# Attention pipeline: PSUM bank rotation for the norm transposes, and the query high/low split issued one half at a time

A Trainium2 kernel in raw Bass, reviewed for correctness before it was run.

## The reference

~~~python
import numpy as np
import jax
import jax.numpy as jnp
def _softmax(x, axis=-1):
    return jax.nn.softmax(x, axis=axis)
def _gelu(x):
    return jax.nn.gelu(x, approximate=True)
def _silu(x):
    return jax.nn.silu(x)
def _sigmoid(x):
    return jax.nn.sigmoid(x)
def _layernorm(x, axis=-1, eps=1e-05):
    m = jnp.mean(x, axis=axis, keepdims=True)
    v = jnp.var(x, axis=axis, keepdims=True)
    return (x - m) / jnp.sqrt(v + eps)
def _scatter_add(tgt, idx, src, axis=0):
    return tgt.at[idx].add(src)
def _segment_sum(src, seg, n):
    return jax.ops.segment_sum(src, seg, n)
kernel_name = 'mk_perceiver_d1_seqx_r2_4ba89f'
def setup_inputs(seed: int=0):
    np.random.seed(seed)
    _w = jnp.asarray
    def _rec_inputs():
        import jax
        import jax.numpy as jnp
        _rk = jax.random.key(seed)
        x = -0.000125 + 0.9999 * jax.random.normal(jax.random.fold_in(_rk, 1), (2, 512, 512), jnp.float32)
        _lenS = 512 - jax.random.randint(jax.random.fold_in(_rk, 7), (2,), 0, max(1, 512 // 4) + 1, jnp.int32)
        _lenS2 = 8192 - jax.random.randint(jax.random.fold_in(_rk, 8), (2,), 0, max(1, 8192 // 4) + 1, jnp.int32)
        _ctx_1024P = jax.random.normal(jax.random.fold_in(_rk, 11), (2, 16, 512), jnp.float32)
        _ctx_1024c = jax.random.dirichlet(jax.random.fold_in(_rk, 511), 0.3 * jnp.ones((16,), jnp.float32), (2, 8192))
        _ctx_1024t = jnp.einsum('bsk,bkd->bsd', _ctx_1024c, _ctx_1024P)
        _ctx_1024t = _ctx_1024t * jax.lax.rsqrt(jnp.mean(jnp.square(_ctx_1024t)) + 1e-12) * 0.953939
        ctx_1024 = -1.78809e-06 + 0.0312453 * (_ctx_1024t + 0.3 * jax.random.normal(jax.random.fold_in(_rk, 611), (2, 8192, 512), jnp.float32))
        return (x, ctx_1024)
    x, ctx_1024 = _rec_inputs()
    def _L0_xattn_setup():
        import jax, jax.numpy as jnp
        import numpy as np
        E, T, H, F = (16, 1024, 512, 2048)
        key = jax.random.key(seed)
        kx, k1, k2, k3 = jax.random.split(key, 4)
        s = 1.0 / np.sqrt(H)
        return {'x': jax.random.normal(kx, (E, T, H), dtype=jnp.float32), 'w1': jax.random.normal(k1, (E, F, H), dtype=jnp.float32) * s, 'v1': jax.random.normal(k2, (E, F, H), dtype=jnp.float32) * s, 'w2': jax.random.normal(k3, (E, F, H), dtype=jnp.float32) * s}
    _L0_xattn_all = _L0_xattn_setup()
    _L0_xattn_in = {k: v for k, v in _L0_xattn_all.items() if k in ()}
    del _L0_xattn_all
    def _L0_attn_setup():
        import jax, jax.numpy as jnp
        import numpy as np
        DIM = 512
        DIM_HEAD = 64
        HEADS = 8
        INNER = DIM_HEAD * HEADS
        SCALE = DIM_HEAD ** (-0.5)
        COS_SCALE = 1.0
        def layer_norm(x, w, b, eps=1e-05):
            mu = jnp.mean(x, axis=-1, keepdims=True)
            var = jnp.var(x, axis=-1, keepdims=True)
            return (x - mu) * jax.lax.rsqrt(var + eps) * w + b
        key = jax.random.key(seed)
        ks = jax.random.split(key, 6)
        x = jax.random.normal(ks[0], (4, 1024, DIM), dtype=jnp.float32)
        Wq = jax.random.normal(ks[1], (DIM, INNER), dtype=jnp.float32) * DIM ** (-0.5)
        Wkv = jax.random.normal(ks[2], (DIM, 2 * DIM_HEAD), dtype=jnp.float32) * DIM ** (-0.5)
        Wo = jax.random.normal(ks[3], (INNER, DIM), dtype=jnp.float32) * INNER ** (-0.5)
        norm_w = jnp.ones((DIM,), jnp.float32)
        norm_b = jnp.zeros((DIM,), jnp.float32)
        out_norm_w = jnp.ones((DIM,), jnp.float32)
        out_norm_b = jnp.zeros((DIM,), jnp.float32)
        return {'x': x, 'Wq': Wq, 'Wkv': Wkv, 'Wo': Wo, 'norm_w': norm_w, 'norm_b': norm_b, 'out_norm_w': out_norm_w, 'out_norm_b': out_norm_b}
    _L0_attn_all = _L0_attn_setup()
    _L0_attn_in = {k: v for k, v in _L0_attn_all.items() if k in ('Wq', 'Wkv', 'Wo', 'norm_w', 'norm_b', 'out_norm_w', 'out_norm_b')}
    del _L0_attn_all
    def _L0_ffn_setup():
        import jax, jax.numpy as jnp
        import numpy as np
        JITTER_EPS = 0.01
        NEG_INF = -jnp.inf
        def sparsemixer_eval(scores, jitter_eps):
            m1 = jnp.max(scores, axis=-1, keepdims=True)
            ind1 = jnp.argmax(scores, axis=-1)
            factor1 = jnp.maximum(jnp.abs(scores), m1)
            mask1 = jax.lax.stop_gradient((m1 - scores) / factor1 > 2.0 * jitter_eps)
            gates1 = jax.nn.softmax(jnp.where(mask1, NEG_INF, scores), axis=-1)
            mult1 = jnp.take_along_axis(gates1, ind1[:, None], axis=-1)[:, 0]
            E = scores.shape[-1]
            onehot1 = ind1[:, None] == jnp.arange(E)[None, :]
            masked_scores = jnp.where(onehot1, NEG_INF, scores)
            m2 = jnp.max(masked_scores, axis=-1, keepdims=True)
            ind2 = jnp.argmax(masked_scores, axis=-1)
            factor2 = jnp.maximum(jnp.abs(scores), m2)
            mask2 = jax.lax.stop_gradient((m2 - scores) / factor2 > 2.0 * jitter_eps)
            gates2 = jax.nn.softmax(jnp.where(mask2, NEG_INF, masked_scores), axis=-1)
            mult2 = jnp.take_along_axis(gates2, ind2[:, None], axis=-1)[:, 0]
            multiplier = jnp.stack([mult1, mult2], axis=-1)
            selected = jnp.stack([ind1, ind2], axis=-1)
            return (multiplier, selected)
        key = jax.random.key(seed)
        k0, k1, k2, k3, k4 = jax.random.split(key, 5)
        B, S, H, F, E = (2, 512, 512, 1024, 8)
        scale = 0.02
        return {'hidden_states': jax.random.normal(k0, (B, S, H), dtype=jnp.float32), 'router_w': jax.random.normal(k1, (E, H), dtype=jnp.float32) * scale, 'w_gate': jax.random.normal(k2, (E, F, H), dtype=jnp.float32) * scale, 'w_up': jax.random.normal(k3, (E, F, H), dtype=jnp.float32) * scale, 'w_down': jax.random.normal(k4, (E, H, F), dtype=jnp.float32) * scale}
    _L0_ffn_all = _L0_ffn_setup()
    _L0_ffn_in = {k: v for k, v in _L0_ffn_all.items() if k in ('router_w', 'w_gate', 'w_up', 'w_down')}
    del _L0_ffn_all
    return {'x': x, 'ctx_1024': ctx_1024, 'L0_attn_Wq': _L0_attn_in['Wq'], 'L0_attn_Wkv': _L0_attn_in['Wkv'], 'L0_attn_Wo': _L0_attn_in['Wo'], 'L0_attn_norm_w': _L0_attn_in['norm_w'], 'L0_attn_norm_b': _L0_attn_in['norm_b'], 'L0_attn_out_norm_w': _L0_attn_in['out_norm_w'], 'L0_attn_out_norm_b': _L0_attn_in['out_norm_b'], 'L0_ffn_router_w': _L0_ffn_in['router_w'], 'L0_ffn_w_gate': _L0_ffn_in['w_gate'], 'L0_ffn_w_up': _L0_ffn_in['w_up'], 'L0_ffn_w_down': _L0_ffn_in['w_down']}
def reference(x, ctx_1024, L0_attn_Wq, L0_attn_Wkv, L0_attn_Wo, L0_attn_norm_w, L0_attn_norm_b, L0_attn_out_norm_w, L0_attn_out_norm_b, L0_ffn_router_w, L0_ffn_w_gate, L0_ffn_w_up, L0_ffn_w_down):
    import jax
    import jax.numpy as jnp
    def _L0_xattn_ref(x, w1, v1, w2):
        import jax, jax.numpy as jnp
        import numpy as np
        E, T, H, F = (16, 1024, 512, 2048)
        x1 = jnp.einsum('eth,efh->etf', x, w1)
        x2 = jnp.einsum('eth,efh->etf', x, v1)
        h = jax.nn.gelu(x1, approximate=True) * x2
        return jnp.einsum('etf,efh->eth', h, w2)
    def _L0_attn_ref(x, Wq, Wkv, Wo, norm_w, norm_b, out_norm_w, out_norm_b):
        import jax, jax.numpy as jnp
        import numpy as np
        DIM = 512
        DIM_HEAD = 64
        HEADS = 8
        INNER = DIM_HEAD * HEADS
        SCALE = DIM_HEAD ** (-0.5)
        COS_SCALE = 1.0
        def layer_norm(x, w, b, eps=1e-05):
            mu = jnp.mean(x, axis=-1, keepdims=True)
            var = jnp.var(x, axis=-1, keepdims=True)
            return (x - mu) * jax.lax.rsqrt(var + eps) * w + b
        b, n, _ = x.shape
        xn = layer_norm(x, norm_w, norm_b)
        q = xn @ Wq
        kv = xn @ Wkv
        k, v = (kv[..., :DIM_HEAD], kv[..., DIM_HEAD:])
        q = q.reshape(b, n, HEADS, DIM_HEAD).transpose(0, 2, 1, 3) * SCALE
        sim = jnp.einsum('bhid,bjd->bhij', q, k) * COS_SCALE
        attn = jax.nn.softmax(sim.astype(jnp.float32), axis=-1).astype(sim.dtype)
        out = jnp.einsum('bhij,bjd->bhid', attn, v)
        out = out.transpose(0, 2, 1, 3).reshape(b, n, INNER)
        out = out @ Wo
        return layer_norm(out, out_norm_w, out_norm_b)
    def _L0_ffn_ref(hidden_states, router_w, w_gate, w_up, w_down):
        import jax, jax.numpy as jnp
        import numpy as np
        JITTER_EPS = 0.01
        NEG_INF = -jnp.inf
        def sparsemixer_eval(scores, jitter_eps):
            m1 = jnp.max(scores, axis=-1, keepdims=True)
            ind1 = jnp.argmax(scores, axis=-1)
            factor1 = jnp.maximum(jnp.abs(scores), m1)
            mask1 = jax.lax.stop_gradient((m1 - scores) / factor1 > 2.0 * jitter_eps)
            gates1 = jax.nn.softmax(jnp.where(mask1, NEG_INF, scores), axis=-1)
            mult1 = jnp.take_along_axis(gates1, ind1[:, None], axis=-1)[:, 0]
            E = scores.shape[-1]
            onehot1 = ind1[:, None] == jnp.arange(E)[None, :]
            masked_scores = jnp.where(onehot1, NEG_INF, scores)
            m2 = jnp.max(masked_scores, axis=-1, keepdims=True)
            ind2 = jnp.argmax(masked_scores, axis=-1)
            factor2 = jnp.maximum(jnp.abs(scores), m2)
            mask2 = jax.lax.stop_gradient((m2 - scores) / factor2 > 2.0 * jitter_eps)
            gates2 = jax.nn.softmax(jnp.where(mask2, NEG_INF, masked_scores), axis=-1)
            mult2 = jnp.take_along_axis(gates2, ind2[:, None], axis=-1)[:, 0]
            multiplier = jnp.stack([mult1, mult2], axis=-1)
            selected = jnp.stack([ind1, ind2], axis=-1)
            return (multiplier, selected)
        B, S, H = hidden_states.shape
        E = router_w.shape[0]
        x = hidden_states.reshape(-1, H)
        T = x.shape[0]
        logits = x @ router_w.T
        routing_weights, selected = sparsemixer_eval(logits, JITTER_EPS)
        tok = jnp.arange(T)
        dense_w = jnp.zeros((T, E), dtype=x.dtype)
        dense_w = dense_w.at[tok, selected[:, 0]].add(routing_weights[:, 0])
        dense_w = dense_w.at[tok, selected[:, 1]].add(routing_weights[:, 1])
        out = jnp.zeros_like(x)
        for e in range(E):
            h = jax.nn.silu(x @ w_gate[e].T) * (x @ w_up[e].T)
            out = out + dense_w[:, e:e + 1] * (h @ w_down[e].T)
        return out.reshape(B, S, H)
    x = x + _L0_xattn_ref(_layernorm(x, axis=-1), ctx_1024, ctx_1024, ctx_1024)
    x = x + _L0_attn_ref(_layernorm(x, axis=-1), L0_attn_Wq, L0_attn_Wkv, L0_attn_Wo, L0_attn_norm_w, L0_attn_norm_b, L0_attn_out_norm_w, L0_attn_out_norm_b)
    x = x + _L0_ffn_ref(_layernorm(x, axis=-1), L0_ffn_router_w, L0_ffn_w_gate, L0_ffn_w_up, L0_ffn_w_down)
    return x
_drawn_inputs = setup_inputs
def setup_inputs(seed=0):
    import zlib
    import numpy as np
    out = dict(_drawn_inputs(seed))
    spreads = {'L0_attn_norm_w': (1.0, 0.6),
     'L0_attn_norm_b': (0.0, 0.8),
     'L0_attn_out_norm_w': (1.0, 0.6),
     'L0_attn_out_norm_b': (0.0, 0.8)}
    factors = {'L0_attn_Wq': 8.0,
     'L0_ffn_router_w': 8.0,
     'L0_ffn_w_gate': 8.0,
     'L0_ffn_w_up': 8.0,
     'L0_ffn_w_down': 8.0}
    for name, (base, spread) in spreads.items():
        noise = np.random.default_rng([zlib.crc32(name.encode()), seed]).standard_normal(out[name].shape)
        drawn = base * np.exp(spread * noise) if base else spread * noise
        out[name] = jnp.asarray(drawn.astype(out[name].dtype))
    for name, factor in factors.items():
        out[name] = (out[name] * factor).astype(out[name].dtype)
    return out
~~~

## The kernel before

This version passed the check below.

Parts that the change does not touch are left out, as marked.

~~~python
from contextlib import ExitStack
import concourse.bass as bass
from concourse import mybir
F32 = mybir.dt.float32
F32R = mybir.dt.float32r
ALU = mybir.AluOpType
ACT = mybir.ActivationFunctionType
AX_X = mybir.AxisListType.X
P = 128
EPS = 1e-5
JITTER = 2.0 * 0.01
LOWEST = -3.0e38
def build(nc, x, ctxN_in, ctxT_in, Wq, Wkv, Wo, norm_w, norm_b, out_norm_w, out_norm_b, routerT, gate_upT, downT, out):
    B, S, D = x.shape
    L = ctxN_in.shape[1]
    E, NF = gate_upT.shape[:2]
    DH = Wkv.shape[1] // 2
    HEADS = Wq.shape[1] // DH
    SCALE = float(DH) ** -0.5
    KD = D // P
    NT = B * S // P
    TB = NT // B
    NC = L // P
    T = B * S
    PAIRS = HEADS // 2
    UNITS = HEADS * TB
    assert B == 2 and D == 512 and S == 512 and DH == 64 and KD == TB and NC % 4 == 0 and NF == 8
    SLOTS = 5
    HEAD_STEPS = 8
    x_dram = x.rearrange("b (t p) d -> p (b t) d", p=P)
    out_dram = out.rearrange("b (t p) d -> p (b t) d", p=P)
    ctxN_pairs = ctxN_in.rearrange("b (j u p) d -> (b j) p u d", u=2, p=P)
    with ExitStack() as top:
        def sem(name):
            return top.enter_context(nc.semaphore(name))
        def sb(scope, name, shape, dt=F32):
            return scope.enter_context(nc.sbuf_tensor(name, shape, dt))
        def split_sb(scope, name, shape):
            return sb(scope, name + "_hi", shape, F32R), sb(scope, name + "_lo", shape, F32R)
        bank = [top.enter_context(nc.psum_tensor(f"bank{i}", [P, 512], F32)) for i in range(8)]
        TURN = bank[0:2]
        X1, ACC = bank[2:4], bank[4:8]
        SIM, HEAD_OUT = bank[2:4] + bank[6:7], bank[4:6]
        K_BANK, V_BANK = (bank[0], bank[7]), (bank[1], bank[6])
        Q_BANK = ((bank[2], bank[4], bank[5], bank[7]), (bank[7], bank[4], bank[5], bank[7]))
        NORM_BANKS = bank[7:8]
        Y_OF = (bank[2:4] + bank[0:2], bank[0:2] + bank[6:8])
        GATE, UP, DOWN_OUT = bank[2:4], bank[4:6], bank[6:8]
        x_res = sb(top, "x_res", [P, NT, D])
        xT_hi, xT_lo = split_sb(top, "xT", [P, KD, T])
        xn = sb(top, "xn", [P, TB, D])
        ident = sb(top, "ident", [P, P])
        rank = sb(top, "rank", [P, E])
        neg_half = sb(top, "neg_half", [P, TB])
        rw_raw = sb(top, "rw_raw", [P, KD, E])
        rw = sb(top, "rw", [P, KD, 2, E], F32R)
        NORMS = ("a", "b", "b2", "c", "y")
        stats = {n: sb(top, f"stats_{n}", [P, NT, 6]) for n in NORMS}
        mv = {n: sb(top, f"mv_{n}", [P, NT, 2]) for n in NORMS}
        var_eps = {n: sb(top, f"var_eps_{n}", [P, NT]) for n in NORMS}
        rstd = {n: sb(top, f"rstd_{n}", [P, NT]) for n in NORMS}
        shift = {n: sb(top, f"shift_{n}", [P, NT]) for n in ("b2", "y")}
        logitT = sb(top, "logitT", [2 * E, T])
        logit2 = sb(top, "logit2", [P, NT, 2 * E])
        logit = sb(top, "logit", [P, NT, E])
        r_gap = sb(top, "r_gap", [P, 2, NT, E])
        r_exp = sb(top, "r_exp", [P, 2, NT, E])
        r_hot = sb(top, "r_hot", [P, 2, NT, E])
        r_keep = sb(top, "r_keep", [P, 2, NT, E])
        r_tmp = [sb(top, f"r_tmp{i}", [P, NT, E]) for i in range(5)]
        r_top = sb(top, "r_top", [P, 2, NT])
        r_red = sb(top, "r_red", [P, 2, NT])
# ... lines 73 to 81 left out
        w1 = ExitStack()
        wkv_raw = sb(w1, "wkv_raw", [P, KD, 2 * DH])
        wq_hi, wq_lo = split_sb(w1, "wq", [P, KD, D])
        wkv_hi, wkv_lo = split_sb(w1, "wkv", [P, KD, 2 * DH])
        w1.close()
        gu_raw = sb(top, "gu_raw", [P, 2, 2, KD, P])
# ... lines 88 to 104 left out
        prob = sb(b_, "prob", [P, SLOTS, S])
        q_o = sb(b_, "q_o", [P, PAIRS, 2, S], F32R)
        kT_hi, kT_lo = split_sb(b_, "kT", [P, S])
        vT = activated[:, 0, :]
        vp_hi, vp_lo = split_sb(b_, "vp", [P, TB, 3, DH])
        neg_max = sb(b_, "neg_max", [P, B * UNITS])
        row_sum = sb(b_, "row_sum", [P, B * UNITS])
        row_inv = sb(b_, "row_inv", [P, B * UNITS])
        b_.close()
        ab.close()
# ... lines 115 to 130 left out
        xT_hi_done = {n: sem(f"xT_{n}_hi") for n in "abc"}
        xT_lo_done = {n: sem(f"xT_{n}_lo") for n in "abc"}
        ctxT_loaded = [sem("ctxT_loaded0"), sem("ctxT_loaded1")]
        ctxN_loaded = [sem("ctxN_loaded0"), sem("ctxN_loaded1")]
# ... lines 135 to 139 left out
        w_hi_done, w_lo_done, pads_zero = sem("w_hi_done"), sem("w_lo_done"), sem("pads_zero")
        proj_done, proj_hi_done, proj_lo_done = sem("proj_done"), sem("proj_hi_done"), sem("proj_lo_done")
        vT_done, v_turned, v_hi_done, v_lo_done = sem("vT_done"), sem("v_turned"), sem("v_hi_done"), sem("v_lo_done")
        sim_done, max_done, exp_done = sem("sim_done"), sem("max_done"), sem("exp_done")
        inv_done, prob_done = sem("inv_done"), sem("prob_done")
        prob_turned, probT_hi_done, probT_lo_done = sem("prob_turned"), sem("probT_hi_done"), sem("probT_lo_done")
        pv_done, oT_hi_done, oT_lo_done = sem("pv_done"), sem("oT_hi_done"), sem("oT_lo_done")
        y_begun, y_done, y_copied, self_added = sem("y_begun"), sem("y_done"), sem("y_copied"), sem("self_added")
        gu_loaded = [sem("gu_loaded0"), sem("gu_loaded1")]
# ... lines 149 to 162 left out
        def tile_cols(t):
            return slice(t * P, (t + 1) * P)
        USES = 1 + PAIRS
        LOS = 2 + 2 * PAIRS
        def split_to(p):
            return 2 + 2 * (p + 1)
        TURN_LAG, SPLIT_LAG = 5, 4
        OUT_LAG = SPLIT_LAG + TB + 2
        PIPE = UNITS + OUT_LAG
# ... lines 172 to 175 left out
        Y_STAT_AT, Y_SHIFT_AT, Y_ADD_AT, C_STAT_AT, C_NORM_AT = 3, 10, 15, 16, 26
        X_BIAS_AT = 22
        TURN_AT = (26, 30)
        Q_AT = {1: 2, 2: 7, 3: 15}
        KV_AT = 36
# ... lines 181 to 183 left out
        ADD_ORDER = (2, 0, 1, 3)
        def q_at(u):
            return [p for p in Q_AT if Q_AT[p] == u]
        def group(n, g):
# ... lines 188 to 192 left out
        NORM_TURN, LOGITS_AT, ROUTE_AT = NF - 1, NF, NF + 1
        CTX_TURN = ({5: (TB, TB + 1), 6: (TB + 2, TB + 3)}, {6: (0, 1), 7: (2, 3)})
# ... lines 195 to 248 left out
        def _(pool):
# ... lines 250 to 256 left out
            def power(n, g):
                pool.wait_ge(norm_var[n], g + 1)
                tiles = slice(group(n, g).start, group(n, g).stop)
                nc.gpsimd.tensor_tensor(rstd[n][:, tiles], var_eps[n][:, tiles], neg_half[:, 0:len(group(n, g))],
                                        ALU.pow).then_inc(norm_rstd[n], 1)
# ... lines 262 to 309 left out
            for b in range(B):
                for u in range(UNITS):
                    v = UNITS * b + u
                    pool.wait_ge(inv_done, v + 1)
                    p = prob[:, v % SLOTS, :]
# ... lines 315 to 328 left out
        def _(act):
            def xT_hi_tile(n, t, banks):
                act.wait_ge(xn_turned[n], t + 1)
                nc.scalar.activation(xT_hi[:, :, tile_cols(t)], quarters(banks[t % len(banks)]), ACT.Copy).then_inc(xT_hi_done[n], 1)
            for t in range(TB):
                xT_hi_tile("a", t, bank)
            def ctxT_hi_step(g, k, landed, first=False):
                act.wait_ge(ctxT_loaded[(k // 2) % 2], landed)
                if not first:
                    act.wait_ge(x1_done, g - 1)
                nc.scalar.activation(ctxT_hi[:, k % 2], ctxT_raw[:, (k // 2) % 2, :, tile_cols(k % 2)],
                                     ACT.Copy).then_inc(ctxT_hi_done, 1)
            def gelu_step(g, k, first=False):
                act.wait_ge(x1_done, g + 1)
# ... lines 343 to 345 left out
            def hid_hi_step(g, k, first=False):
                act.wait_ge(hid_done, g + 1)
                if not first:
                    act.wait_ge(cross_done, g - 1)
                nc.scalar.activation(hidT_hi[:, k % 2, :], hid[:, k % 2, :], ACT.Copy).then_inc(hidT_hi_done, 1)
            def weight_hi(k):
                if k == 0:
                    act.wait_ge(w_loaded, 48)
                raw, hi = ((w_raw, wq_hi), (wo_raw, wo_hi))[k // KD]
                c = k % KD
                nc.scalar.activation(hi[:, c, :], raw[:, c, :], ACT.Copy).then_inc(w_hi_done, 1)
                if k == 2 * KD - 1:
                    nc.scalar.activation(wkv_hi[:], wkv_raw[:], ACT.Copy).then_inc(w_hi_done, 1)
            def cross_step(g, k, landed, ahead2=True, ahead1=True, first=False):
                if ahead2:
# ... lines 361 to 368 left out
            for b in range(B):
                g0 = b * NC
                for k in range(HEAD_STEPS):
                    for t in CTX_TURN[b].get(k, ()):
                        xT_hi_tile("ab"[b], t, TURN)
                    cross_step(g0 + k, k, landed_at(g0 + k + 2), first=(b == 0 and k == 0))
                    if b == 1:
                        weight_hi(k)
                with act.Fori(HEAD_STEPS // 4, NC // 4 - 1) as i:
                    for k in range(4):
                        cross_step(4 * i + (g0 + k), k, 16 * i + landed_at(g0 + k + 2))
                for k in range(NC - 4, NC):
                    last = b == B - 1
                    cross_step(g0 + k, k, landed_at(g0 + k + 2), ahead2=not last or k < NC - 2, ahead1=not last or k < NC - 1)
            def guT_hi_step(m, slot, landed, free=None):
                act.wait_ge(gu_loaded[slot], landed)
                if free is not None:
                    act.wait_ge(up_done, free)
                nc.scalar.activation(guT_hi[:, slot], gu_raw[:, slot], ACT.Copy).then_inc(guT_hi_done, 1)
            def k_hi(b):
                act.wait_ge(proj_done, USES * b + 1)
                ps = K_BANK[b]
                nc.scalar.activation(vT[DH:P, :], ps[DH:P, :], ACT.Copy).then_inc(vT_done, 1)
                for half in (slice(0, DH), slice(DH, P)):
                    nc.scalar.activation(kT_hi[half, :], ps[0:DH, :], ACT.Copy).then_inc(proj_hi_done, 1)
            def v_hi(b):
                act.wait_ge(v_turned, b + 1)
                if b == 1:
                    act.wait_ge(pv_done, HEADS)
                nc.scalar.activation(vp_hi[:, :, 1, :], V_BANK[b][:, 0:TB * DH].rearrange("p (t d) -> p t d", t=TB),
                                     ACT.Copy).then_inc(v_hi_done, 1)
            def q_hi(b, p):
                act.wait_ge(proj_done, USES * b + 2 + p)
                if b == 1:
                    if p < PAIRS - 1:
                        act.wait_ge(y_begun, 1)
                    else:
                        act.wait_ge(y_done, TB)
                for r, half in enumerate((slice(0, DH), slice(DH, P))):
                    nc.scalar.activation(q_o[half, p, r, :], Q_BANK[b][p][half, :], ACT.Copy,
                                         scale=SCALE).then_inc(proj_hi_done, 1)
            def y_copy(b):
                for t in range(TB):
                    act.wait_ge(y_done, TB * b + t + 1)
                    if b == 1:
                        act.wait_ge(self_added, t + 1)
                    nc.scalar.activation(y_sb[:, t, :], Y_OF[b][t][:, :], ACT.Copy).then_inc(y_copied, 1)
            def normalised(n, i, tile, done):
                act.wait_ge(norm_shift[n], 1)
                nc.scalar.activation(tile, tile, ACT.Identity, bias=shift[n][:, i:i + 1],
                                     scale=rstd[n][:, i:i + 1]).then_inc(done, 1)
            k_hi(0)
            q_hi(0, 0)
            v_hi(0)
            for b in range(B):
                if b == 1:
                    q_hi(1, 0)
                    y_copy(0)
                for u in range(PIPE):
                    v = UNITS * b + u
                    if 0 <= u - SPLIT_LAG < UNITS:
                        w, i, h = v - SPLIT_LAG, (u - SPLIT_LAG) % TB, (u - SPLIT_LAG) // TB
                        act.wait_ge(prob_turned, w + 1)
                        if HEADS * b + h >= 2:
                            act.wait_ge(pv_done, HEADS * b + h - 1)
                        nc.scalar.activation(probT_hi[:, h % 2, :, tile_cols(i)], quarters(TURN[w % 2]),
                                             ACT.Copy).then_inc(probT_hi_done, 1)
                    if u < UNITS:
                        act.wait_ge(max_done, v + 1)
                        if v >= SLOTS:
                            act.wait_ge(prob_turned, v - SLOTS + 1)
                        nc.scalar.activation(prob[:, v % SLOTS, :], SIM[u % 3][:, :], ACT.Exp,
                                             bias=neg_max[:, v:v + 1], accum_out=row_sum[:, v:v + 1]).then_inc(exp_done, 1)
                    t = tile_at(u, (B2_SHIFT_AT, Y_SHIFT_AT)[b] + 1, 1)
                    if t is not None and b == 0:
                        normalised("b2", TB + t, xn[:, t, :], b_scaled)
                    elif t is not None:
                        normalised("y", t, y_sb[:, t, :], y_scaled)
                    for p in q_at(u):
                        q_hi(b, p)
                    t = tile_at(u, TURN_AT[b], 2)
                    if t is not None:
                        xT_hi_tile("bc"[b], (TB, 0)[b] + t, NORM_BANKS)
                    p = pair_out(u)
                    if p is not None:
                        act.wait_ge(pv_done, HEADS * b + 2 * p + 2)
                        nc.scalar.activation(q_o[:, p, 0, :], HEAD_OUT[p % 2][:, :], ACT.Copy).then_inc(oT_hi_done, 1)
                    if b == 0 and u == KV_AT:
                        k_hi(1)
                    if b == 0 and u == PIPE - 1:
                        v_hi(1)
                    if b == 1 and u == UNITS:
                        nc.scalar.activation(rw[:, :, 0, :], rw_raw[:], ACT.Copy).then_inc(rw_hi_done, 1)
                        for m in range(2):
                            guT_hi_step(m, m, 16)
            def dnT_hi_step(e, c, landed, first):
                act.wait_ge(down_loaded[(c // 2) % 2], landed)
                if not first:
                    act.wait_ge(down_done, NT * e)
                nc.scalar.activation(dnT_hi[:, c, :], down_raw[:, c % 4, :], ACT.Copy).then_inc(dnT_hi_done, 1)
            def silu_step(n, v, first):
                act.wait_ge(gate_done, v + 1)
                if not first:
                    act.wait_ge(act_done, v - 1)
                nc.scalar.activation(activated[:, n % 2, :], GATE[n % 2][:, :], ACT.Silu).then_inc(silu_done, 1)
            def hT_hi_step(c, s, n, v):
                act.wait_ge(act_done, v + 1)
                nc.scalar.activation(hT_hi[:, c, s * S:(s + 1) * S], hid[:, n % 2, :], ACT.Copy).then_inc(hT_hi_done, 1)
            def expert(e, first, last):
                for n, (c, s) in enumerate(hidden_order(first)):
                    v = 2 * NF * e + n
                    k = n - NF if first else n // 2
                    if first and n == NORM_TURN:
                        for t in range(TB, NT):
                            xT_hi_tile("c", t, Y_OF[1])
                    if first:
                        guT_hi_step(n + 2, n % 2, 16 * (n // 2 + 2), n + 1)
# ... lines 486 to 500 left out
        def _(dve):
            V = nc.vector
            def stat_tile(n, src, t):
                V.bn_stats(stats[n][:, t, :], src).then_inc(norm_stat[n], 1)
            def stat_end(n, g):
# ... lines 506 to 509 left out
                dve.wait_ge(norm_stat[n], 2 * tiles.stop)
                tiles = slice(tiles.start, tiles.stop)
                V.tensor_scalar_add(var_eps[n][:, tiles], mv[n][:, tiles, 1], EPS).then_inc(norm_var[n], 1)
            def shift_tiles(n, g):
                dve.wait_ge(norm_rstd[n], g + 1)
                tiles = slice(group(n, g).start, group(n, g).stop)
                V.scalar_tensor_tensor(shift[n][:, tiles], mv[n][:, tiles, 0], -1.0, rstd[n][:, tiles],
                                       ALU.mult, ALU.mult).then_inc(norm_shift[n], 1)
            def norm_tile(n, t, done):
                V.tensor_scalar(xn[:, t % TB, :], x_res[:, t, :], mv[n][:, t, 0:1], rstd[n][:, t:t + 1],
                                ALU.subtract, ALU.mult).then_inc(done, 1)
            def xT_lo_tile(n, t, banks):
                dve.wait_ge(xT_hi_done[n], t + 1)
                V.tensor_tensor(xT_lo[:, :, tile_cols(t)], quarters(banks[t % len(banks)]), f32(xT_hi[:, :, tile_cols(t)]),
                                ALU.subtract).then_inc(xT_lo_done[n], 1)
            def b_first(b, t):
                norm_tile("b", TB * b + t, b_plain)
# ... lines 527 to 545 left out
            for t in range(TB):
                xT_lo_tile("a", t, bank)
            def ctxT_lo_step(g, k):
                dve.wait_ge(ctxT_hi_done, g + 1)
# ... lines 550 to 613 left out
            for b in range(B):
                g0 = b * NC
                if b == 1:
                    dve.wait_ge(cross_done, NC)
                    for t in range(TB):
                        xt = x_res[:, t, :]
                        V.tensor_tensor(xt, ACC[t][:, :], xt, ALU.add).then_inc(cross_added, 1)
                for k in range(HEAD_STEPS):
                    for t in CTX_TURN[b].get(k, ()):
                        xT_lo_tile("ab"[b], t, TURN)
                    cross_step(g0 + k, k, landed_at(g0 + k + 1), first=(b == 0 and k == 0))
                    (a_norm_part, b_norm_part)[b](k)
                with dve.Fori(HEAD_STEPS // 4, NC // 4 - 1) as i:
                    for k in range(4):
                        cross_step(4 * i + (g0 + k), k, 16 * i + landed_at(g0 + k + 1))
                for k in range(NC - 4, NC):
                    last = b == B - 1
                    cross_step(g0 + k, k, landed_at(g0 + k + 1), ahead2=not last or k < NC - 2, ahead1=not last or k < NC - 1)
            def guT_lo_step(m, slot):
                dve.wait_ge(guT_hi_done, m + 1)
                V.tensor_tensor(guT_lo[:, slot], gu_raw[:, slot], f32(guT_hi[:, slot]), ALU.subtract).then_inc(guT_lo_done, 1)
            def k_lo(b):
                dve.wait_ge(proj_hi_done, LOS * b + 2)
                for half in (slice(0, DH), slice(DH, P)):
                    V.tensor_tensor(kT_lo[half, :], K_BANK[b][0:DH, :], f32(kT_hi[0:DH, :]), ALU.subtract).then_inc(proj_lo_done, 1)
            def v_lo(b):
                dve.wait_ge(v_hi_done, b + 1)
                V.tensor_tensor(vp_lo[:, :, 1, :], V_BANK[b][:, 0:TB * DH].rearrange("p (t d) -> p t d", t=TB),
                                f32(vp_hi[:, :, 1, :]), ALU.subtract).then_inc(v_lo_done, 1)
            def q_lo(b, p):
                dve.wait_ge(proj_hi_done, LOS * b + split_to(p))
                for r, (own, other) in enumerate(((slice(0, DH), slice(DH, P)), (slice(DH, P), slice(0, DH)))):
                    V.scalar_tensor_tensor(q_o[other, p, r, :], Q_BANK[b][p][own, :], SCALE, f32(q_o[own, p, r, :]),
                                           ALU.mult, ALU.subtract).then_inc(proj_lo_done, 1)
            k_lo(0)
            q_lo(0, 0)
            v_lo(0)
            def b_behind(u):
                t = tile_at(u, ADD_AT, 1)
                if t is not None:
                    if t == 0:
                        dve.wait_ge(cross_done, B * NC)
                    xt = x_res[:, TB + ADD_ORDER[t], :]
                    V.tensor_tensor(xt, ACC[ADD_ORDER[t]][:, :], xt, ALU.add).then_inc(cross_added, 1)
                t = tile_at(u, B_STAT_AT, 1)
                if t is not None:
                    dve.wait_ge(cross_added, TB + t + 1)
                    stat_tile("b", x_res[:, TB + ADD_ORDER[t], :], TB + ADD_ORDER[t])
                if u == B_STAT_AT + TB:
                    stat_end("b", 1)
                t = tile_at(u, B_FIRST_AT, 1)
                if t is not None:
                    if t == 0:
                        dve.wait_ge(norm_rstd["b"], 2)
                        dve.wait_ge(xn_turned["b"], TB)
                    b_first(1, t)
                t = tile_at(u, B2_STAT_AT, 1)
                if t is not None:
# ... lines 672 to 697 left out
                    stat_tile("c", x_res[:, t, :], t)
                if u == C_STAT_AT + 2 * TB - 1:
                    stat_end("c", 0)
                t = tile_at(u, C_NORM_AT, 2)
                if t is not None:
                    if t == 0:
                        dve.wait_ge(norm_rstd["c"], 1)
                        dve.wait_ge(xn_turned["b"], NT)
                    norm_tile("c", t, xn_ready["c"])
            for b in range(B):
                if b == 1:
                    q_lo(1, 0)
                for u in range(PIPE):
                    v = UNITS * b + u
                    if u < UNITS:
                        dve.wait_ge(sim_done, v + 1)
                        V.tensor_reduce(neg_max[:, v:v + 1], SIM[u % 3][:, :], AX_X, ALU.max, negate=True).then_inc(max_done, 1)
                    if 0 <= u - 1 < UNITS:
                        dve.wait_ge(exp_done, v)
                        V.reciprocal(row_inv[:, v - 1:v], row_sum[:, v - 1:v]).then_inc(inv_done, 1)
                    if 0 <= u - SPLIT_LAG < UNITS:
                        w, i, h = v - SPLIT_LAG, (u - SPLIT_LAG) % TB, (u - SPLIT_LAG) // TB
                        dve.wait_ge(probT_hi_done, w + 1)
                        V.tensor_tensor(probT_lo[:, h % 2, :, tile_cols(i)], quarters(TURN[w % 2]),
                                        f32(probT_hi[:, h % 2, :, tile_cols(i)]), ALU.subtract).then_inc(probT_lo_done, 1)
                    (b_behind, c_behind)[b](u)
                    for p in q_at(u):
                        q_lo(b, p)
                    t = tile_at(u, TURN_AT[b] + 1, 2)
                    if t is not None:
                        xT_lo_tile("bc"[b], (TB, 0)[b] + t, NORM_BANKS)
                    p = pair_out(u - 1)
                    if p is not None:
                        dve.wait_ge(oT_hi_done, PAIRS * b + p + 1)
                        V.tensor_tensor(q_o[:, p, 1, :], HEAD_OUT[p % 2][:, :], f32(q_o[:, p, 0, :]),
                                        ALU.subtract).then_inc(oT_lo_done, 1)
                    if b == 0 and u == KV_AT:
                        k_lo(1)
                    if b == 1 and u == UNITS:
                        dve.wait_ge(rw_hi_done, 1)
                        V.tensor_tensor(rw[:, :, 1, :], rw_raw[:], f32(rw[:, :, 0, :]), ALU.subtract).then_inc(rw_lo_done, 1)
                        for m in range(2):
                            guT_lo_step(m, m)
                if b == 0:
                    v_lo(1)
            def over_experts(ap):
                return ap.unsqueeze(2).broadcast_to([P, NT, E])
            def route_parts():
                step = [0]
                def then(ins):
                    step[0] += 1
                    ins.then_inc(route_step, 1)
                    dve.wait_ge(route_step, step[0])
                first, second = 0, 1
                magnitude, limit, cand, others, rest = r_tmp
                ranks = rank[:].unsqueeze(1).broadcast_to([P, NT, E])
                dve.wait_ge(logits_turned, 1)
# ... lines 755 to 822 left out
            def expert(e, first, last):
                for n, (c, s) in enumerate(hidden_order(first)):
                    v = 2 * NF * e + n
                    k = n - NF if first else n // 2
                    if first and n == NORM_TURN:
                        for t in range(TB, NT):
                            xT_lo_tile("c", t, Y_OF[1])
                    if first and n == LOGITS_AT:
                        for half in range(2):
                            dve.wait_ge(logits_done, half + 1)
                            V.tensor_copy(logitT[:, half * S:(half + 1) * S], TURN[half][0:2 * E, :]).then_inc(logits_copied, 1)
                    if first:
                        guT_lo_step(n + 2, n % 2)
# ... lines 836 to 860 left out
        def _(pe):
            def product(out_ap, pairs, start=True, stop=True):
                n = len(pairs)
                for i, ((l_hi, l_lo), (r_hi, r_lo)) in enumerate(pairs):
                    nc.tensor.matmul(out_ap, l_lo, r_hi, start=start and i == 0, stop=False)
                    nc.tensor.matmul(out_ap, l_hi, r_lo, start=False, stop=False)
                    last = nc.tensor.matmul(out_ap, l_hi, r_hi, start=False, stop=stop and i == n - 1)
                return last
            def turn(dst, src):
                for i in range(4):
                    last = nc.tensor.transpose(dst[:, tile_cols(i)], src[:, tile_cols(i)], ident[:])
                return last
            def xn_turn(n, t, banks):
                pe.wait_ge(xn_ready[n], t + 1)
                if t >= len(banks):
                    pe.wait_ge(xT_lo_done[n], t - len(banks) + 1)
                turn(banks[t % len(banks)], xn[:, t % TB, :]).then_inc(xn_turned[n], 1)
            def xT_cols(c, lo, n):
                return xT_hi[:, c, lo:lo + n], xT_lo[:, c, lo:lo + n]
            pe.wait_ge(const_ready, 3 + E)
            for t in range(TB):
                xn_turn("a", t, bank)
            pe.wait_ge(xT_lo_done["a"], TB)
            def x1_step(b, g, k, first=False):
                pe.wait_ge(ctxT_lo_done, g + 1)
# ... lines 886 to 898 left out
            def k_and_v(b):
                pe.wait_ge(xT_lo_done["b"], TB * (b + 1))
                product(K_BANK[b][:, :], [((wkv_hi[:, c, :], wkv_lo[:, c, :]), xT_cols(c, b * S, S))
                                              for c in range(KD)]).then_inc(proj_done, 1)
            def v_turn(b):
                pe.wait_ge(vT_done, b + 1)
                for t in range(TB):
                    last = nc.tensor.transpose(V_BANK[b][:, t * DH:(t + 1) * DH], vT[DH:P, tile_cols(t)], ident[DH:P, DH:P])
                last.then_inc(v_turned, 1)
            def q_pair(b, p):
# ... lines 909 to 912 left out
                elif p == 0:
                    pe.wait_ge(proj_lo_done, LOS + split_to(-1))
                elif p == PAIRS - 1:
                    pe.wait_ge(proj_lo_done, LOS + split_to(0))
                product(Q_BANK[b][p][:, :], [((wq_hi[:, c, tile_cols(p)], wq_lo[:, c, tile_cols(p)]), xT_cols(c, b * S, S))
                                                  for c in range(KD)]).then_inc(proj_done, 1)
            def cross_step(b, g, k, ahead1=True, start=False, stop=False, first=False):
# ... lines 920 to 925 left out
            for b in range(B):
                g0 = b * NC
                for k in range(HEAD_STEPS):
                    for t in CTX_TURN[b].get(k, ()):
                        xn_turn("ab"[b], t, TURN)
                    cross_step(b, g0 + k, k, start=(k == 0), first=(b == 0 and k == 0))
                with pe.Fori(HEAD_STEPS // 4, NC // 4 - 1) as i:
# ... lines 933 to 936 left out
                if b == 0:
                    pe.wait_ge(xT_lo_done["a"], NT)
                    cross_step(1, g0 + NC - 1, NC - 1, stop=True)
                else:
# ... lines 941 to 945 left out
            def y_begin(b):
                pe.wait_ge(oT_lo_done, PAIRS * (b + 1) - 1)
                for t in range(TB):
                    last = product(Y_OF[b][t][:, :],
                                   [((q_o[:, p, 0, tile_cols(t)], q_o[:, p, 1, tile_cols(t)]), (wo_hi[:, p, :], wo_lo[:, p, :]))
                                    for p in range(PAIRS - 1)], stop=False)
                last.then_inc(y_begun, 1)
            def y_end(b):
                pe.wait_ge(oT_lo_done, PAIRS * (b + 1))
                p = PAIRS - 1
                for t in range(TB):
                    product(Y_OF[b][t][:, :],
                            [((q_o[:, p, 0, tile_cols(t)], q_o[:, p, 1, tile_cols(t)]), (wo_hi[:, p, :], wo_lo[:, p, :]))],
                            start=False).then_inc(y_done, 1)
            pe.wait_ge(pads_zero, 4)
            for b in range(B):
                for u in range(PIPE):
                    v = UNITS * b + u
                    if u < UNITS:
                        h, i = u // TB, u % TB
                        if u % (2 * TB) == 0:
                            pe.wait_ge(proj_lo_done, LOS * b + split_to(h // 2))
                        if b == 1 and u < 3:
                            pe.wait_ge(y_copied, (1, 2, TB)[u])
# ... lines 970 to 972 left out
                        if u >= 3:
                            pe.wait_ge(exp_done, v - 2)
                        q = q_o[:, h // 2, h % 2, tile_cols(i)]
                        nc.tensor.matmul(SIM[u % 3][:, :], q, kT_lo[:], start=True, stop=False)
                        nc.tensor.matmul(SIM[u % 3][:, :], q, kT_hi[:], start=False, stop=True).then_inc(sim_done, 1)
                    if u >= OUT_LAG:
                        h, j = (u - OUT_LAG) // TB, (u - OUT_LAG) % TB
                        if j == 0:
                            pe.wait_ge(probT_lo_done, TB * (HEADS * b + h + 1))
                            n = PAIRS * b + h // 2
                            if h % 2 == 0 and n >= 2:
                                pe.wait_ge(oT_lo_done, n - 1)
                        pad = slice(1, 3) if h % 2 == 0 else slice(0, 2)
                        last = product(HEAD_OUT[(h // 2) % 2][:, :],
                                       [((vp_hi[:, j, pad].rearrange("p a d -> p (a d)"),
                                          vp_lo[:, j, pad].rearrange("p a d -> p (a d)")),
                                         (probT_hi[:, h % 2, j, :], probT_lo[:, h % 2, j, :]))],
                                       start=h % 2 == 0 and j == 0, stop=h % 2 == 1 and j == TB - 1)
                        if j == TB - 1:
                            last.then_inc(pv_done, 1)
                    if 0 <= u - TURN_LAG < UNITS:
                        w = v - TURN_LAG
                        pe.wait_ge(prob_done, w + 1)
                        if w >= 2:
                            pe.wait_ge(probT_lo_done, w - 1)
                        turn(TURN[w % 2], prob[:, w % SLOTS, :]).then_inc(prob_turned, 1)
                    t = tile_at(u, TURN_AT[b], 2)
                    if t is not None:
                        if t == 0:
                            pe.wait_ge(proj_lo_done, LOS * (b + 1))
                        xn_turn("bc"[b], (TB, 0)[b] + t, NORM_BANKS)
                    for p in q_at(u):
                        q_pair(b, p)
                    if b == 0 and u == KV_AT:
                        k_and_v(1)
                    if b == 0 and u == KV_AT + 2:
                        v_turn(1)
                if b == 0:
                    q_pair(1, 0)
                else:
                    pe.wait_ge(xT_lo_done["c"], TB)
                y_begin(b)
                y_end(b)
            def hidden(e, n, slot, s, first):
                v = 2 * NF * e + n
                if not (first and n < 2):
                    pe.wait_ge(act_done, v - 1)
                for kind, bank_of, done in ((0, GATE, gate_done), (1, UP, up_done)):
                    product(bank_of[n % 2][:, :],
                            [((guT_hi[:, slot, kind, j, :], guT_lo[:, slot, kind, j, :]), xT_cols(j, s * S, S))
                             for j in range(KD)]).then_inc(done, 1)
            def expert(e, first, last):
                for n, (c, s) in enumerate(hidden_order(first)):
                    if first:
                        if n == NORM_TURN:
                            pe.wait_ge(y_copied, NT)
                            for t in range(TB, NT):
                                xn_turn("c", t, Y_OF[1])
                        if n == LOGITS_AT:
                            pe.wait_ge(xT_lo_done["c"], NT)
                            pe.wait_ge(rw_lo_done, 1)
                            for half in range(2):
                                for j in range(KD):
                                    both = rw[:, j].rearrange("p r e -> p (r e)")
                                    x_hi, x_lo = xT_cols(j, half * S, S)
                                    nc.tensor.matmul(TURN[half][0:2 * E, :], both, x_lo, start=(j == 0), stop=False)
                                    last = nc.tensor.matmul(TURN[half][0:2 * E, :], both, x_hi, start=False, stop=(j == KD - 1))
                                last.then_inc(logits_done, 1)
                        if n == LOGITS_AT + 1:
# ... lines 1042 to 1066 left out
def kernel(**inputs):
# ... lines 1068 to 1089 left out
    for name, a in laid.items():
        a = _np.ascontiguousarray(a)
        arrays[f"in_{name}"] = a
        args.append(nc.dram_tensor(f"in_{name}", a.shape, _mybir.dt.from_np(a.dtype), kind="ExternalInput").ap())
    out = nc.dram_tensor("out_x", given["x"].shape, F32, kind="ExternalOutput").ap()
# ... lines 1095 to 1098 left out
~~~

## The change

The change removes serialisation around the normalised-tile transposes inside the attention pipeline. They shared bank 7 alone; now they rotate over bank 7 and banks that should be idle by then: a head-output bank, and the third score bank after the last scores are used. New PE waits guard the borrowed banks. The query split on ScalarE and VectorE is also issued one 64-partition half per pipeline step, so each step carries less work ahead of the softmax.

~~~diff
--- before.py
+++ after.py
@@ -42,9 +42,9 @@
         X1, ACC = bank[2:4], bank[4:8]
         SIM, HEAD_OUT = bank[2:4] + bank[6:7], bank[4:6]
         K_BANK, V_BANK = (bank[0], bank[7]), (bank[1], bank[6])
         Q_BANK = ((bank[2], bank[4], bank[5], bank[7]), (bank[7], bank[4], bank[5], bank[7]))
-        NORM_BANKS = bank[7:8]
+        NORM_BANKS = ((bank[7], bank[5], bank[7], bank[6]), (bank[7], bank[6], bank[7], bank[6]))
         Y_OF = (bank[2:4] + bank[0:2], bank[0:2] + bank[6:8])
         GATE, UP, DOWN_OUT = bank[2:4], bank[4:6], bank[6:8]
         x_res = sb(top, "x_res", [P, NT, D])
         xT_hi, xT_lo = split_sb(top, "xT", [P, KD, T])
@@ -396,17 +396,18 @@
                 if b == 1:
                     act.wait_ge(pv_done, HEADS)
                 nc.scalar.activation(vp_hi[:, :, 1, :], V_BANK[b][:, 0:TB * DH].rearrange("p (t d) -> p t d", t=TB),
                                      ACT.Copy).then_inc(v_hi_done, 1)
-            def q_hi(b, p):
+            def q_hi(b, p, halves=(0, 1)):
                 act.wait_ge(proj_done, USES * b + 2 + p)
                 if b == 1:
                     if p < PAIRS - 1:
                         act.wait_ge(y_begun, 1)
                     else:
                         act.wait_ge(y_done, TB)
-                for r, half in enumerate((slice(0, DH), slice(DH, P))):
-                    nc.scalar.activation(q_o[half, p, r, :], Q_BANK[b][p][half, :], ACT.Copy,
+                for r in halves:
+                    own = slice(r * DH, (r + 1) * DH)
+                    nc.scalar.activation(q_o[own, p, r, :], Q_BANK[b][p][own, :], ACT.Copy,
                                          scale=SCALE).then_inc(proj_hi_done, 1)
             def y_copy(b):
                 for t in range(TB):
                     act.wait_ge(y_done, TB * b + t + 1)
@@ -443,13 +444,14 @@
                     if t is not None and b == 0:
                         normalised("b2", TB + t, xn[:, t, :], b_scaled)
                     elif t is not None:
                         normalised("y", t, y_sb[:, t, :], y_scaled)
-                    for p in q_at(u):
-                        q_hi(b, p)
+                    for r in range(2):
+                        for p in q_at(u - r):
+                            q_hi(b, p, (r,))
                     t = tile_at(u, TURN_AT[b], 2)
                     if t is not None:
-                        xT_hi_tile("bc"[b], (TB, 0)[b] + t, NORM_BANKS)
+                        xT_hi_tile("bc"[b], (TB, 0)[b] + t, NORM_BANKS[b])
                     p = pair_out(u)
                     if p is not None:
                         act.wait_ge(pv_done, HEADS * b + 2 * p + 2)
                         nc.scalar.activation(q_o[:, p, 0, :], HEAD_OUT[p % 2][:, :], ACT.Copy).then_inc(oT_hi_done, 1)
@@ -639,11 +641,12 @@
             def v_lo(b):
                 dve.wait_ge(v_hi_done, b + 1)
                 V.tensor_tensor(vp_lo[:, :, 1, :], V_BANK[b][:, 0:TB * DH].rearrange("p (t d) -> p t d", t=TB),
                                 f32(vp_hi[:, :, 1, :]), ALU.subtract).then_inc(v_lo_done, 1)
-            def q_lo(b, p):
-                dve.wait_ge(proj_hi_done, LOS * b + split_to(p))
-                for r, (own, other) in enumerate(((slice(0, DH), slice(DH, P)), (slice(DH, P), slice(0, DH)))):
+            def q_lo(b, p, halves=(0, 1)):
+                for r in halves:
+                    dve.wait_ge(proj_hi_done, LOS * b + split_to(p) - 1 + r)
+                    own, other = slice(r * DH, (r + 1) * DH), slice((1 - r) * DH, (2 - r) * DH)
                     V.scalar_tensor_tensor(q_o[other, p, r, :], Q_BANK[b][p][own, :], SCALE, f32(q_o[own, p, r, :]),
                                            ALU.mult, ALU.subtract).then_inc(proj_lo_done, 1)
             k_lo(0)
             q_lo(0, 0)
@@ -720,13 +723,14 @@
                         dve.wait_ge(probT_hi_done, w + 1)
                         V.tensor_tensor(probT_lo[:, h % 2, :, tile_cols(i)], quarters(TURN[w % 2]),
                                         f32(probT_hi[:, h % 2, :, tile_cols(i)]), ALU.subtract).then_inc(probT_lo_done, 1)
                     (b_behind, c_behind)[b](u)
-                    for p in q_at(u):
-                        q_lo(b, p)
+                    for r in range(2):
+                        for p in q_at(u - 1 - r):
+                            q_lo(b, p, (r,))
                     t = tile_at(u, TURN_AT[b] + 1, 2)
                     if t is not None:
-                        xT_lo_tile("bc"[b], (TB, 0)[b] + t, NORM_BANKS)
+                        xT_lo_tile("bc"[b], (TB, 0)[b] + t, NORM_BANKS[b])
                     p = pair_out(u - 1)
                     if p is not None:
                         dve.wait_ge(oT_hi_done, PAIRS * b + p + 1)
                         V.tensor_tensor(q_o[:, p, 1, :], HEAD_OUT[p % 2][:, :], f32(q_o[:, p, 0, :]),
@@ -999,9 +1003,15 @@
                     t = tile_at(u, TURN_AT[b], 2)
                     if t is not None:
                         if t == 0:
                             pe.wait_ge(proj_lo_done, LOS * (b + 1))
-                        xn_turn("bc"[b], (TB, 0)[b] + t, NORM_BANKS)
+                        if (b, t) == (0, 1):
+                            pe.wait_ge(oT_lo_done, 2)
+                        if t == TB - 1:
+                            pe.wait_ge(exp_done, UNITS * b + UNITS - 2)
+                        if t >= 2:
+                            pe.wait_ge(xT_lo_done["bc"[b]], (TB, 0)[b] + t - 1)
+                        xn_turn("bc"[b], (TB, 0)[b] + t, NORM_BANKS[b])
                     for p in q_at(u):
                         q_pair(b, p)
                     if b == 0 and u == KV_AT:
                         k_and_v(1)
~~~

## The check

The check is the build for the chip, then a run in the instruction-level simulator with its race detector on. The run must end, and the outputs must be finite and agree with the reference within bounds. The ways it can end:

A. it passes
B. a data race: two accesses to the same memory (SBUF, PSUM or DRAM) that nothing orders, a PSUM bank conflict among them
C. a semaphore race: a wait that different increments can meet, or an increment or clear that is not ordered with a wait and can change what the wait sees
D. deadlock or hang: instructions wait on each other for ever, whether the build finds the cycle, the simulator stops, or the run times out
E. NaN or inf turns up in an output or on the way
F. wrong values: finite, but they differ from the reference by more than the check allows
G. a read of memory that was never written or still holds another tile's data, or an access out of bounds
H. the build refuses the kernel: no space, an operand or instruction that the hardware rules do not allow, or a check of the builder such as low-precision accumulation
I. the chip stops the program with an error

## The review, before the run

Numbers used: UNITS=32, TB=4, OUT_LAG=10, PIPE=42, LOS=10, split_to(p)=4+2p. Norm turns run at u=26,28,30,32 for b=0 and u=30,32,34,36 for b=1.

**Query halves.** ScalarE issues half r at `Q_AT[p]+r`; VectorE issues it at `Q_AT[p]+1+r`.
- For p=1, `proj_hi_done` goes 4→5→6, and `split_to(p) - 1 + r` asks for 5 then 6. Each batch still totals 10.
- PE waits at u=8, 16 and 24 need VectorE trips 4, 9 and 17, so there is no cycle.
- Writes to `q_o` stay disjoint in r and partition half.
- VectorE half 0 may now read a Q bank while ScalarE reads the other half. These are different 32-partition quadrants, which the Trainium skill's PSUM page measures as clean. A bank-wide checker would object.

**b=0 bank rotation (7, 5, 7, 6).** Tiles 4..7 index `banks[t % 4]` alike on all three engines.
- Tile 4, bank 7: `proj_lo_done` ≥ 10 covers Q pair 3. Safe.
- Tile 5, bank 5: `oT_lo_done` ≥ 2 frees head pair 1. Pair 3 reopens bank 5 at u=34, after the u=32 wait for `xT_lo_done` ≥ 6. Safe.
- Tile 6, bank 7: `xT_lo_done` ≥ 5. Safe.
- Tile 7, bank 6 at u=32: the last score unit in `SIM[2]` is u=29, and `exp_done` ≥ 30 covers it. Safe.
- `k_and_v(1)` waits for all eight tiles before banks 7 and 6 are reused.

**b=1 bank rotation (7, 6, 7, 6).**
- Tile 0, bank 7: `proj_lo_done` ≥ 20. Safe.
- Tile 2, bank 7: `xT_lo_done["c"]` ≥ 1. Safe.
- Tile 3, bank 6 at u=36: `exp_done` ≥ 62 and `xT_lo_done` ≥ 2. Safe.
- Tile 1 enters bank 6 at u=32, and none of the new guards applies. `(b, t) == (0, 1)` is false, `t == TB - 1` is false and `t >= 2` is false. With four banks, `xn_turn`'s own reuse wait needs t ≥ 4.

Bank 6 last held scores for u=29, global unit 61. Its Exp on ScalarE raises `exp_done` to 62. What PE has observed by the tile-1 transpose:
- At u=31, the score wait `exp_done` ≥ v-2 = 61 covers only unit 60.
- At u=32, `turn` of w=59 needs `prob_done` ≥ 60, which reaches back only to the Exp of unit 59.
- The same turn needs `probT_lo_done` ≥ 58, from VectorE trip 29. That trip has already done the max of unit 61, so the max read is ordered. Its other waits are `exp_done` ≥ 61 and `probT_hi_done` ≥ 58.
- ScalarE trip 29 issues that probT_hi copy before the Exp of unit 61, so the chain stops just short of the Exp.
- `xn_ready["c"]` ≥ 2 comes from VectorE trip 28 (`C_NORM_AT`=26, step 2), which is earlier still.

So ScalarE's Exp read of bank 6 and PE's transpose write to the same bank and partitions are unordered. The `exp_done` ≥ 62 wait exists, but for b=1 it arrives two turns late. In time the Exp may often finish first, so values could come out right, but an ordering-based detector should report it. This place deserves the least trust.

**Elsewhere.** `y_begin(1)` follows `xT_lo_done["c"]` ≥ 4, so `Y_OF[1]` is clear. All touched semaphores keep one incrementing engine. Shapes, dtypes and arithmetic are unchanged, and no unwritten memory is read.

A 9%, B 84%, C 1%, D 2%, E 0.5%, F 2%, G 0.5%, H 0.5%, I 0.5%.

Forecast: B.

## The result

The version failed with a data race.

~~~text
PsumBankConflict: PSUM bank conflict (core 0): PE WRITE(bank6) and the earlier Activation READ(bank6) both use PSUM bank 6, partitions 0-31, and nothing orders them: the earlier instruction is Activation instruction #571 and engine PE is only synchronized with Activation instructions through #570. Two engines may not access one 2048-byte PSUM bank within the same 32-partition quadrant at the same time, reads included and whether or not their bytes overlap (here partitions 0-127 on Activation and 0-127 on PE): the bank is one single-ported RAM per partition and the hardware does not arbitrate. On trn2 the NEFF runs to completion and NRT reports TRAINIUM_NC_ERROR_TYPE_PSUM_COLLISION (NRT_EXEC_COMPLETED_WITH_ERR, code 1004), a colliding read can return corrupted data and a colliding Activation or DVE write is mostly dropped; measured for every pairing of a PE write, an Activation read or write and a DVE read or write in one block, clean across quadrants and across banks. Order the two with a semaphore wait, or put them on different banks. (neuron-cc's scheduler fences such pairs, in a pass concourse does not run; Tile serializes the accesses to each PSUM bank.)
Prior Instruction I-1387 : ACT Activation wait:S[prob_turned]>=57 out=[dt.float32@prob_set+512:[[2560, 128], [1, 512]], dt.float32@row_sum_set+61:[[64, 128], [1, 1]]] in=[dt.float32@bank6_set:[[512, 128], [1, 512]], dt.float32@neg_max_set+61:[[64, 128], [1, 1]], 1, 0] func=ActivationFunctionType.Exp  update:S[exp_done]++1
Current Instruction I-5597 :  PE Matmult wait:S[xn_c_ready]>=2 out=[dt.float32@bank6_set:[[512, 128], [1, 128]]] in=[dt.float32@ident_set:[[128, 128], [1, 128]], dt.float32@xn_set+512:[[2048, 128], [1, 128]]] start_tensor_calc=True stop_tensor_calc=True is_transpose=True tile_size=(128, 128) tile_position=(0, 0) 
~~~

## The repair

A later version passed the same check. Against the failing version:

~~~diff
--- before.py
+++ after.py
@@ -1000,19 +1000,19 @@
                         if w >= 2:
                             pe.wait_ge(probT_lo_done, w - 1)
                         turn(TURN[w % 2], prob[:, w % SLOTS, :]).then_inc(prob_turned, 1)
                     t = tile_at(u, TURN_AT[b], 2)
                     if t is not None:
                         if t == 0:
                             pe.wait_ge(proj_lo_done, LOS * (b + 1))
                         if (b, t) == (0, 1):
                             pe.wait_ge(oT_lo_done, 2)
-                        if t == TB - 1:
+                        if NORM_BANKS[b][t] is SIM[2]:
                             pe.wait_ge(exp_done, UNITS * b + UNITS - 2)
                         if t >= 2:
                             pe.wait_ge(xT_lo_done["bc"[b]], (TB, 0)[b] + t - 1)
                         xn_turn("bc"[b], (TB, 0)[b] + t, NORM_BANKS[b])
                     for p in q_at(u):
                         q_pair(b, p)
                     if b == 0 and u == KV_AT:
                         k_and_v(1)
                     if b == 0 and u == KV_AT + 2:
~~~

## Why

**The fault.** The change gives the b=1 turns the banks `(bank[7], bank[6], bank[7], bank[6])`. Bank 6 is also the third score bank, because `SIM` is `bank[2:4] + bank[6:7]`. A PE turn into bank 6 must therefore come after the last Exp that reads scores there.

The guard added for this is `if t == TB - 1:` with `pe.wait_ge(exp_done, UNITS * b + UNITS - 2)`. It fits batch 0, where only t=3 uses bank 6. In batch 1 both t=1 and t=3 use bank 6, and the guard runs only at t=3. At t=1 the other two guards are skipped too: `(b, t) == (0, 1)` is false and `t >= 2` is false. With a four-entry bank tuple, the wait inside `xn_turn` starts only at t=4.

**Matching the message.** The prior instruction writes `row_sum` column 61 and waits for `prob_turned` ≥ 57. That is the Exp of v=61, since v − SLOTS + 1 = 57. It is trip u=29 of b=1, and 29 % 3 = 2 selects bank 6. The current instruction waits for `xn_c_ready` ≥ 2 and reads `xn` from element 512. That is tile t=1 of norm "c", in PE trip u=32 (`TURN_AT[1]` is 30 and the step is 2).

**What PE knows of ScalarE at that point.**
- The score step of u=31 waited for `exp_done` ≥ 61, which covers units 0 to 60.
- The turn of w=59 at u=32 waits for `prob_done` ≥ 60, which reaches back to the Exp of unit 59.
- It also waits for `probT_lo_done` ≥ 58. VectorE does that subtraction in trip 29 after `probT_hi_done` ≥ 58, which is the ScalarE copy of w=57.

In ScalarE's trip 29 the copy of w=57 comes first and the Exp of v=61 directly follows it. This matches "only synchronized with Activation instructions through #570" when the earlier access is #571. PE is exactly one ScalarE instruction short. VectorE's max of unit 61 precedes its trip-29 subtraction, so that read of bank 6 is ordered.

**The repair.** The only changed line replaces `if t == TB - 1:` with `if NORM_BANKS[b][t] is SIM[2]:`. For b=1 the wait `exp_done` ≥ 32 + 30 = 62 now runs at t=1, and again at t=3, where it is already met. The 62nd increment is the Exp of unit 61. Units 62 and 63 use `SIM[0]` and `SIM[1]`, so no later Exp reads bank 6. For b=0 the condition still picks only t=3, so nothing changes there.

This is a cure and does not merely silence the check: the transpose really waits for the read to finish. It adds no cycle, because that Exp needs only PE work issued before trip 32, and the repaired version passed. The split of the query halves, the `oT_lo_done` guard and the `xT_lo_done` guard are the same in both versions and have nothing to do with the failure.

**Not settled.** The message proves missing order. It does not show whether the Exp and the transpose overlapped in time in that run, nor whether the output values would have been right.

## On a chip

Yes, it could do harm whenever the two instructions overlap in time: the Trainium skill's page "PSUM — Partial Sum Buffer" measures a TensorE write against a ScalarE read of one bank and quadrant as raising `PSUM_COLLISION` (status 1004), with colliding reads mostly getting wrong data, and the tool message names the same error and says a colliding read can return corrupted data. Such wrong data would enter `prob` and `row_sum` for unit 61; whether the overlap would occur at this kernel's timing is not shown.

## The review in hindsight

The review was right in letter, place and mechanism. What decided it was evaluating each guard at every (b, t) separately: "`(b, t) == (0, 1)` is false, `t == TB - 1` is false and `t >= 2` is false."

It then did not stop at the missing wait. It asked whether some other wait supplied the order and followed each chain back to ScalarE. Its finding that the `probT_hi` copy is issued before the Exp of unit 61, "so the chain stops just short of the Exp", is the same gap the tool reports between #570 and #571. It also closed VectorE's max read correctly, and the message names only the Activation read. No real flaw shows in the deciding steps.

## What to carry to other kernels

When a buffer rotation uses a different table per batch, evaluate every guard for every (batch, tile) pair. A guard keyed on a tile index that fits one table can miss an entry of the other, so key it on the bank being borrowed and check that its count covers that bank's last user in each batch.
When a direct wait is missing, trace the transitive waits down to the exact instruction on the other engine. An adjacent earlier instruction being ordered does not order the next one, and PSUM needs this for reads as well as writes.
